# A change to a kernel

A Trainium2 kernel in Tile. Each change is traced through the code before it is run; then its result is given, and at the end why.

## The inputs

From the reference program:

~~~python
kernel_name = 'mk_adaln_attn_ffn_d1_seqx_r4_d3fd16'
~~~

The reference program's inputs, by name, type and shape:

~~~text
x: float32 [4, 512, 512]
fside_BxSxS_0: float32 [4, 512, 512]
cond_512: float32 [4, 128]
L0_cond_w: float32 [512]
L0_cond_u: float32 [512]
L0_attn_W_qkvz: float32 [12288, 512]
L0_attn_W_ba: float32 [64, 512]
L0_attn_conv_w: float32 [8192, 4]
L0_attn_dt_bias: float32 [32]
L0_attn_A_log: float32 [32]
L0_attn_norm_w: float32 [128]
L0_attn_W_out: float32 [512, 4096]
L0_cond2_w: float32 [512]
L0_cond2_u: float32 [512]
L0_ffn_weight: float32 [512, 512]
L0_ffn_bias: float32 [512]
~~~

## The kernel

This version passes the check below. Parts that the changes do not touch are left out, as marked.

~~~python
from contextlib import ExitStack
import concourse.bass as bass
import concourse.tile as tile
from concourse import mybir
from concourse.masks import make_identity
from concourse._compat import with_exitstack
F32 = mybir.dt.float32
I32 = mybir.dt.int32
AF = mybir.ActivationFunctionType
ALU = mybir.AluOpType
AX = mybir.AxisListType
PSUM = bass.MemoryType.PSUM
P = 128
# ... lines 14 to 20 stand in the diff
    shape[axis] = n
    return ap.to_broadcast(shape)
def backwards(ap):
    (ps, pn), (fs, fn) = ap.ap
    return bass.AP(ap.tensor, ap.offset + fs * (fn - 1), [[ps, pn], [-fs, fn]])
@with_exitstack
def kernel_body(
    ctx: ExitStack,
    tc: tile.TileContext,
    x: bass.AP,
    fside: bass.AP,
    cond: bass.AP,
# ... lines 33 to 46 left out
):
    nc = tc.nc
    B, S, D = x.shape
    HV = A_log.shape[0]
    HQ = HV // 2
    HD = norm_w.shape[0]
    KT = D // P
    NC = S // P
# ... lines 55 to 62 left out
    V, A, G, T, Q = (InOrder(e) for e in (nc.vector, nc.scalar, nc.gpsimd, nc.tensor, nc.sync))
    NB = P // BS
    NM = 2 * NC
    NU = B * HQ
    const = ctx.enter_context(tc.tile_pool(name="const", bufs=1))
    dram = ctx.enter_context(tc.tile_pool(name="dram", bufs=1, space=bass.MemoryType.DRAM))
    pp = ctx.enter_context(tc.tile_pool(name="pp", bufs=1, space=PSUM))
    banks = {"pp": 2, "pj": 3, "inv": 1, "st": 2}
    def bank(tag, name):
        return pp.tile([P, 512], F32, tag=tag, name=name, bufs=banks[tag])
    ident = const.tile([P, P], F32, name="ident")
# ... lines 74 to 90 left out
    for what, op in (("d", ALU.is_gt), ("t", ALU.is_ge)):
# ... lines 92 to 100 left out
    for i in range(2):
        t = const.tile([P, NM, P], F32, name=f"inv_t{i}")
        G.memset(t, 0.0)
        inv_t.append(t)
        t = const.tile([2 * BS, NM, 3 * BS], F32, name=f"inv_n{i}")
        G.memset(t, 0.0)
        inv_n.append(t)
    wu = const.tile([P, 4, KT], F32, name="wu")
    for n, v in enumerate((w1, w2, u1, u2)):
        Q.dma_start(out=wu[:, n, :], in_=v.rearrange("(n p) -> p n", p=P))
    alog = const.tile([P, HV], F32, name="alog")
    Q.dma_start(out=alog, in_=A_log.partition_broadcast(P))
    dtb = const.tile([P, HV], F32, name="dtb")
# ... lines 114 to 140 stand in the diff
    wosc = dram.tile([HQ, 2, P, D], F32, name="wosc")
    NG = (NU + GROUP - 1) // GROUP
    gsc = dram.tile([B, HQ, NC * 2 * P], F32, name="gsc")
    blocks_m = dram.tile([NG, GROUP, NB, NM, BS, BS], F32, name="blocks_m")
    blocks_n = dram.tile([NG, GROUP, NB, NM, BS, BS], F32, name="blocks_n")
    blocks_t = dram.tile([NG, GROUP, NB, NM, BS, BS], F32, name="blocks_t")
# ... lines 147 to 153 stand in the diff
        sp = main.enter_context(tc.tile_pool(name="sp", bufs=1))
        u1p = main.enter_context(tc.tile_pool(name="u1", bufs=1))
        u2p = main.enter_context(tc.tile_pool(name="u2", bufs=2))
        sm = main.enter_context(tc.tile_pool(name="sm", bufs=4))
        xT, cT, beta, gsum, eg = {}, {}, {}, {}, {}
# ... lines 159 to 164 stand in the diff
        ps = bank("pj", "ps_wba")
        for k in range(KT):
            T.transpose(
                ps[:, k * 2 * HV : (k + 1) * 2 * HV], wba_raw[:, k * P : (k + 1) * P],
                ident[: 2 * HV, : 2 * HV],
            )
        A.copy(wbaT.rearrange("p k o -> p (k o)"), ps[:, : KT * 2 * HV])
        cw = wp.tile([P, 4 * HQ, 4], F32, name="cw")
        Q.dma_start(out=cw, in_=conv_w.rearrange("(n p) k -> p n k", p=P))
        def load_slice(w, what):
            raw = ld.tile([P, NC, P], F32, tag="raw", name=f"raw_{what}_{w['name']}")
            src = {"k": fside, "x": x}[what]
            d = slice(w["cb"] * P, (w["cb"] + 1) * P)
            Q.dma_start(out=raw, in_=src[w["b"], :, d].rearrange("(c p) d -> p c d", p=P))
            w["raw_" + what] = raw
        def turn_slice(w, what):
            ps = w["ps_" + what] = bank("pj", f"ps_{what}_{w['name']}")
            for c in range(NC):
                T.transpose(ps[:, c * P : (c + 1) * P], w["raw_" + what][:, c, :], ident)
        def wkv_start(n, b, cb, homes=None):
            w = {"n": n, "b": b, "cb": cb, "name": f"{n}_{b}_{cb}"}
            def tile_of(what):
                pool, tag = (homes or {}).get(what, (wkp, what))
                return pool.tile([P, S], F32, tag=tag, name=f"{what}_{w['name']}")
            w["tile"] = tile_of
            if n == 0 and cb == 0:
                xT[b] = bp.tile([P, KT, S], F32, tag="xT", name=f"xT_{b}")
                cT[b] = bp.tile([P, KT, S], F32, tag="cT", name=f"cT_{b}")
            return w
# ... lines 194 to 196 left out
        def wkv_bound(w):
            n, cb, k = w["n"], w["cb"], w["k"]
            w["ek"] = w["tile"]("ek")
            V.tensor_scalar_min(w["ek"], k, 30.0)
            w["d"] = w["tile"]("d")
            V.tensor_scalar(w["d"], k, wu[:, 2 + n, cb : cb + 1], 30.0, ALU.add, ALU.min)
        def wkv_exp(w):
            A.activation(w["ek"], w["ek"], AF.Exp)
            A.activation(w["d"], w["d"], AF.Exp)
        def wkv_x(w):
            if w["n"] == 0:
                b, cb = w["b"], w["cb"]
                A.activation(cT[b][:, cb], w["ps_x"], AF.Exp, scale=-1.0)
                A.copy(xT[b][:, cb], w["ps_x"])
        def wkv_mix(w):
            w["ekv"] = w["tile"]("ekv")
            G.tensor_tensor(w["ekv"], w["ek"], w["k"], ALU.mult)
            G.tensor_tensor(w["d"], w["d"], w["ek"], ALU.subtract)
        def wkv_scan(w, what, back):
            n, b, cb = w["n"], w["b"], w["cb"]
            dec = decay[:, n, cb, b : b + 1].to_broadcast([P, S])
            src = w["ek" if what == "d" else "ekv"]
# ... lines 219 to 244 left out
            V.scalar_tensor_tensor(dst, num, scale[:, b : b + 1], w["df"], ALU.mult, ALU.mult)
            if n == 1:
                Q.dma_start(out=base2[b, cb], in_=num)
        def gates_product(g):
            b = g["b"]
            ps = bank("pj", f"ps_ba_{b}")
            ba = ps[:, : NC * 2 * HV].rearrange("p (c o) -> p c o", c=NC)
            for c in range(NC):
                for k in range(KT):
                    T.matmul(
                        ba[:, c, :], lhsT=cT[b][:, k, c * P : (c + 1) * P],
                        rhs=wbaT[:, k, :], start=(k == 0), stop=(k == KT - 1),
                    )
            g["ba"] = ps[:, : NC * 2 * HV].rearrange("p (c q f r) -> p c q f r", c=NC, f=2, r=2)
# ... lines 259 to 275 left out
        def gates_series(g):
# ... lines 277 to 292 left out
        def gates_sum(g):
            n = NC * HV
            ps = g["ps"] = bank("pj", f"ps_g_{g['b']}")
            flat = g["y"].rearrange("p c h -> p (c h)")
            for i, lhsT in enumerate((tri_le, tri_gt, ones)):
                T.matmul(ps[:, i * n : (i + 1) * n], lhsT=lhsT, rhs=flat, start=True, stop=True)
        def gates_keep(g):
            b, n, ps = g["b"], NC * HV, g["ps"]
            eg[b] = bp.tile([P, 3, NC, HV], F32, tag="eg", name=f"eg_{b}")
            A.activation(eg[b].rearrange("p a c h -> p (a c h)"), ps[:, : 3 * n], AF.Exp)
            gsum[b] = bp.tile([P, 2, NC, HV], F32, tag="gsum", name=f"gsum_{b}")
            sums = gsum[b].rearrange("p s c h -> p s (c h)")
            A.copy(sums[:, 0], ps[:, :n])
            V.tensor_scalar_mul(sums[:, 1], ps[:, :n], -1.0)
            g["flat"] = wkp.tile([P, S], F32, tag="ekv", name=f"sp_f_{b}")
            V.tensor_copy(
                g["flat"][:, :n].rearrange("p (q c r) -> p q c r", q=HQ, c=NC),
                gsum[b][:, 0].rearrange("p c (q r) -> p q c r", r=2),
            )
        def gates_turn(g):
            g["pt"] = bank("pj", f"ps_gt_{g['b']}")
            T.transpose(g["pt"][: NC * HV, :P], g["flat"][:, : NC * HV], ident)
        def gates_rows(g):
            b, n = g["b"], NC * HV
# ... lines 317 to 326 stand in the diff
            u[f"w{r}"] = w
            part = u[f"wpart{r}"] = w[:, :, P:] if r == 5 else w[:, :, :P]
            if b:
                Q.dma_start(out=part, in_=wsc[hq, r].rearrange("p (k o) -> p k o", k=KT))
                return
            raw = u[f"wraw{r}"] = ld.tile([P, D], F32, tag="raw", name=f"wraw_{n}_{r}")
            row = hq * SLAB + r * P
            Q.dma_start(out=raw, in_=W_qkvz[row : row + P, :])
        def slab_turn(n, r):
            b, hq, u = unit(n)
            if b == 0:
                ps = u[f"wps{r}"] = bank("pj", f"ps_w_{n}_{r}")
                for k in range(KT):
                    T.transpose(
                        ps[:, k * P : (k + 1) * P], u[f"wraw{r}"][:, k * P : (k + 1) * P], ident
                    )
        def slab_end(n, r):
            b, hq, u = unit(n)
            if b == 0:
                part = u[f"wpart{r}"]
                A.copy(part, u[f"wps{r}"].rearrange("p (k o) -> p k o", k=KT))
                if B > 1:
                    Q.dma_start(out=wsc[hq, r].rearrange("p (k o) -> p k o", k=KT), in_=part)
        def out_start(n, h):
# ... lines 351 to 355 left out
            raw = u[f"woraw{h}"] = ld.tile([P, KT, P], F32, tag="raw", name=f"woraw_{n}_{h}")
            f = (2 * hq + h) * HD
            Q.dma_start(out=raw, in_=W_out[:, f : f + HD].rearrange("(n p) f -> p n f", p=P))
        def out_turn(n, h):
# ... lines 360 to 364 left out
        def out_end(n, h):
# ... lines 366 to 370 left out
        def project(n, r, half):
            b, hq, u = unit(n)
            if half == 0:
                u[f"pp{r}"] = bank("pp", f"ps_p_{n}_{r}")
            for k in (2 * half, 2 * half + 1):
                T.matmul(
                    u[f"pp{r}"], lhsT=u[f"w{r}"][:, k, :], rhs=cT[b][:, k, :], start=(k == 0),
                    stop=(k == KT - 1),
                )
        def tap(n, r, back):
            b, hq, u = unit(n)
            blk = (hq, HQ + hq, 2 * HQ + 2 * hq, 2 * HQ + 2 * hq + 1)[r]
            ps = u[f"pp{r}"]
            if back == 0:
                u[f"y{r}"] = y = u2p.tile([P, S], F32, tag="y", name=f"y_{n}_{r}")
                A.activation(y, ps, AF.Copy, scale=cw[:, blk, 3:4])
                return
            y = u[f"y{r}"]
            V.scalar_tensor_tensor(
                y[:, back:], ps[:, : S - back], cw[:, blk, 3 - back : 4 - back], y[:, back:],
                ALU.mult, ALU.add,
            )
        def taps(n, r):
            for back in (1, 2, 3):
# ... lines 395 to 401 stand in the diff
            b, hq, u = unit(n)
            sq = u[f"sq{r}"] = u2p.tile([P, S], F32, tag="y", name=f"sq_{n}_{r}")
            A.activation(sq, u[f"x{r}"], AF.Square)
        def norms(n, r):
            b, hq, u = unit(n)
            ps = bank("pj", f"pss_{n}_{r}")
            u[f"pss{r}"] = ps[:, :NC]
            for c in range(NC):
                T.matmul(
                    ps[:, c : c + 1], lhsT=u[f"sq{r}"][:, c * P : (c + 1) * P],
                    rhs=ones[:, 0:1], start=True, stop=True,
                )
        def root_start(v, n, name):
            y = sm.tile([P, n], F32, tag=f"rs_y{n}", name=f"rs_y_{name}")
            t = sm.tile([P, n], F32, tag=f"rs_t{n}", name=f"rs_t_{name}")
            V.tensor_single_scalar(t.bitcast(I32), v.bitcast(I32), 1, ALU.logical_shift_right)
            V.tensor_scalar(
                y.bitcast(I32), t.bitcast(I32), -1.0, float(0x5F3759DF), ALU.mult, ALU.add
            )
            return v, y, t
        def root(v, y, t):
            for _ in range(3):
                G.tensor_tensor(t, y, y, ALU.mult)
                G.tensor_tensor(t, t, v, ALU.mult)
                G.tensor_scalar(t, t, -0.5, 1.5, ALU.mult, ALU.add)
                G.tensor_tensor(y, y, t, ALU.mult)
        def gap_load(n, what):
            b, hq, u = unit(n)
            pool, tag = {"d": (mp, "M"), "t": (u2p, "at")}[what]
            dk = u[what] = pool.tile([P, NM, P], F32, tag=tag, name=f"dk{what}_{n}")
            Q.dma_start(
                out=dk.rearrange("p m t -> p (m t)"), in_=gsc[b, hq].partition_broadcast(P)
            )
        def gap_mask(n, what):
            dk = units[n][what]
            G.tensor_tensor(dk, dk, bc(far[what], 1, NM), ALU.add)
        def gap_exp(n, what, part):
            b, hq, u = unit(n)
            dk = u[what]
            sign = 0 if what == "d" else 1
            for m in range(part * NM // 2, (part + 1) * NM // 2):
                A.activation(
                    dk[:, m, :], dk[:, m, :], AF.Exp, scale=2.0 * sign - 1.0,
                    bias=gsum[b][:, sign, m // 2, 2 * hq + m % 2 : 2 * hq + m % 2 + 1],
                )
        def key_norm(n):
            b, hq, u = unit(n)
# ... lines 449 to 470 stand in the diff
        def key_matrix(n, part):
            b, hq, u = unit(n)
            M = u["d"]
            for c in (2 * part, 2 * part + 1):
                for h in range(2):
                    m = 2 * c + h
                    V.scalar_tensor_tensor(
                        M[:, m, :], u["kk"][:, c, :], u["nbr"][:, c, h : h + 1], M[:, m, :],
                        ALU.mult, ALU.mult,
                    )
        def key_blocks(n):
            M = units[n]["d"]
            g, i = divmod(n, GROUP)
            for d in range(NB):
                at = slice(d * BS, (d + 1) * BS)
                Q.dma_start(
                    out=blocks_m[g, i, d].rearrange("m i j -> i m j"), in_=M[at, :, at]
                )
        ROWS = "u d m i j -> (u d m) (i j)"
        group = {}
        def group_size(g):
            return min(GROUP, NU - g * GROUP) * NB * NM
        def group_load(g):
            size = group_size(g)
            L = group[g] = sp.tile([P, BS, BS], F32, tag="L", name=f"L_{g}")
# ... lines 496 to 512 stand in the diff
            A.copy(Lt[:size], L[:size].rearrange("p i j -> p j i"))
            for there, t in ((blocks_n, L), (blocks_t, Lt)):
                Q.dma_start(
                    out=there[g].rearrange(ROWS)[:size],
                    in_=t[:size].rearrange("p i j -> p (i j)"),
                )
        b0, b1, b2, b3 = (slice(d * BS, (d + 1) * BS) for d in range(NB))
        lo, hi = slice(0, 2 * BS), slice(2 * BS, 4 * BS)
        def inverse_load(n):
# ... lines 522 to 533 left out
        def by_matrix(name):
            return bank("inv", name).rearrange("p (m t) -> p m t", m=NM)
        def inverse_1(n):
            b, hq, u = unit(n)
            M, Tt = u["d"], u["Tt"]
            ps = u["i"] = by_matrix(f"ps_i_{n}")
            for to, up, dn in ((b0, b0, b1), (b1, b2, b3)):
                for m in range(NM):
                    T.matmul(
                        ps[to, m, :BS], lhsT=M[dn, m, up], rhs=Tt[dn, m, dn], start=True, stop=True
# ... lines 544 to 550 stand in the diff
            Tn, nv = u["Tn"], u["nv"]
            ps = u["i"] = by_matrix(f"ps_j_{n}")
            for to, at, col in ((b0, b0, b0), (b2, b1, b2)):
                for m in range(NM):
                    T.matmul(
                        ps[to, m, :BS], lhsT=Tn[at, m, col], rhs=nv[at, m, :], start=True, stop=True
                    )
            for m in range(NM):
                T.matmul(
                    ps[b1, m, :BS], lhsT=nv[b0, m, :], rhs=Tn[b0, m, b0], start=True, stop=True
                )
        def inverse_2_end(n):
# ... lines 563 to 567 left out
        def inverse_3(n):
# ... lines 569 to 575 left out
        def inverse_3_end(n):
# ... lines 577 to 589 left out
        def turn(n, r):
# ... lines 591 to 595 left out
        def turn_end(n, r):
            b, hq, u = unit(n)
            ps = u[f"turn{r}"]
            if r == 1:
                kt = u["kt"] = u1p.tile([P, NC, P], F32, tag="kt", name=f"kt_{n}")
                A.copy(kt.rearrange("p c d -> p (c d)"), ps)
                return
            if r == 2:
                u["vb"] = u2p.tile([P, NC, 2, HD], F32, tag="vb", name=f"vb_{n}")
            for c in range(NC):
                A.activation(
                    u["vb"][:, c, r - 2, :], ps[:, c * P : (c + 1) * P], AF.Copy,
                    scale=u["br"][:, c, r - 2 : r - 1],
# ... lines 609 to 615 stand in the diff
        def queries_end(n, part):
            b, hq, u = unit(n)
            two = u["t"][:, 4 * part : 4 * part + 4].rearrange("p (c h) t -> p c h t", c=2)
            V.tensor_tensor(two, bc(u["kq"][:, 2 * part : 2 * part + 2], 2, 2), two, ALU.mult)
        def query_norm(n):
            b, hq, u = unit(n)
            u["qe"] = sm.tile([P, NC], F32, tag="qe", name=f"qe_{n}")
            V.tensor_scalar(
                u["qe"], u["pss0"], HD * EPS, float(HD) * HD * EPS * EPS, ALU.mult, ALU.add
            )
        def z_product(n, j, half):
# ... lines 627 to 636 left out
        def z_silu(n, j):
            b, hq, u = unit(n)
            if j == 0:
                u["nz"] = u1p.tile([P, NC, 2, HD], F32, tag="nz", name=f"nz_{n}")
# ... lines 641 to 643 left out
        def factor(n, what, c, h):
            b, hq, _ = unit(n)
            return eg[b][:, what, c, 2 * hq + h : 2 * hq + h + 1]
        def chunk_r(n, c):
# ... lines 648 to 660 left out
        def chunk_q_end(n, c):
# ... lines 662 to 676 left out
        def chunk_w_end(n, c):
# ... lines 678 to 686 left out
        def chunk_t(n, c):
# ... lines 688 to 699 left out
        def chunk_t_end(n, c):
# ... lines 701 to 704 left out
            if c < NC - 1:
                new = u2p.tile([P, 2, HD], F32, tag="state", name=f"state_{n}_{c}")
                if c:
                    for h in range(2):
                        V.scalar_tensor_tensor(
                            new[:, h, :], u["state"][:, h, :], factor(n, 2, c, h),
                            u["pst"][:, h, :], ALU.mult, ALU.add,
                        )
                else:
                    V.tensor_copy(new, u["pst"][:, 0:2, :])
                u["state"] = new
            if c:
                V.tensor_tensor(u["o"][:, c], u["po"][:, 0:2, :], u["qs"], ALU.add)
            else:
                V.tensor_copy(u["o"][:, c], u["po"][:, 0:2, :])
# ... lines 720 to 726 stand in the diff
        def out_norm(n):
            b, hq, u = unit(n)
            V.scalar_tensor_tensor(u["ms"], u["ms"], 1.0 / HD, bc(u["qe"], 2, 2), ALU.mult, ALU.add)
            u["oroot"] = root_start(u["ms"].rearrange("p c h -> p (c h)"), 2 * NC, f"o_{n}")
        def out_root(n):
            root(*units[n]["oroot"])
        def out_scale(n, h):
# ... lines 734 to 745 left out
        def head_end(n, h):
            b, hq, u = unit(n)
            if h == 0:
                u["hT"] = u1p.tile([P, 2, S], F32, tag="hT", name=f"hT_{n}")
            A.copy(u["hT"][:, h, :], u["ps_h"])
        def out_product(n, db):
            b, hq, u = unit(n)
            ps = u[f"out{db}"] = bank("pj", f"ps_out_{n}_{db}")
            for h in range(2):
                T.matmul(
                    ps, lhsT=u[f"wo{h}"][:, db * P : (db + 1) * P], rhs=u["hT"][:, h, :],
                    start=(h == 0), stop=(h == 1),
                )
        def out_add(n, db):
            b, hq, u = unit(n)
            V.tensor_tensor(xT[b][:, db], xT[b][:, db], u[f"out{db}"], ALU.add)
            if db == KT - 1:
                if hq == HQ - 1:
                    Q.dma_start(out=x1[b], in_=xT.pop(b))
                del units[n]
# ... lines 766 to 898 stand in the diff
                inverse_load(1)
                for f, *rest in later:
                    f(rest[0], *rest[1:])
    with tc.tile_pool(name="fin", bufs=1) as fin, tc.tile_pool(name="fin2", bufs=2) as fin2:
        bias = fin.tile([1, D], F32, name="bias")
        nc.sync.dma_start(out=bias, in_=ffn_b.unsqueeze(0))
        bwT = fin.tile([P, KT, D], F32, name="bwT")
        for n in range(KT):
            w = fin2.tile([P, D], F32, tag="fw", name=f"fw_{n}")
            nc.sync.dma_start(out=w, in_=ffn_w[n * P : (n + 1) * P, :])
            ab = fin2.tile([P, D], F32, tag="fa", name=f"fa_{n}")
# ... lines 910 to 923 left out
            cb_ = fin2.tile([P, KT, S], F32, tag="cb", name=f"cb_{b}")
# ... lines 925 to 956 left out
    arrays, args = {}, []
# ... lines 958 to 961 left out
    for i, (shape, dtype) in enumerate(_OUTS):
# ... lines 963 to 969 left out
~~~

## The check

Each version is built for the chip and then run in the instruction-level simulator with its race detector on. The run must end, and the outputs must be finite and agree with the reference within bounds. A version can fail by a data race, a semaphore race, a deadlock, NaN or inf, wrong values, a read of memory that it has not written, or a refusal by the build. The simulator fills memory that was never written with NaN and refuses most reads of bytes that still belong to an earlier tile. Tile gives a tile its slot at its first write; tiles of one tag take their slots in the order in which the code first writes them, while other ready work may be reordered; a deadlock over slots is found when the kernel is built.

## Change 1, to the kernel above

~~~diff
--- before.py
+++ after.py
@@ -14,7 +14,7 @@
 EPS = 1e-6
 BS = 32
 GROUP = 4
-AHEAD = 5
+AHEAD = 6
 def bc(ap, axis, n):
     ap = ap.unsqueeze(axis)
     shape = list(ap.shape)
@@ -114,27 +114,6 @@
     Q.dma_start(out=dtb, in_=dt_bias.partition_broadcast(P))
     nw = const.tile([P, 1], F32, name="nw")
     Q.dma_start(out=nw, in_=norm_w.rearrange("(p o) -> p o", o=1))
-    tf = const.tile([P, B], F32, name="tf")
-    with tc.tile_pool(name="tcond", bufs=1) as tp:
-        tcond = tp.tile([P, B, cond.shape[1]], F32, name="tcond")
-        Q.dma_start(out=tcond, in_=cond.partition_broadcast(P))
-        V.tensor_reduce(tf, tcond, AX.X, ALU.add)
-    A.activation(tf, tf, AF.Exp, scale=-1.0)
-    V.tensor_scalar_add(tf, tf, 1.0)
-    V.reciprocal(tf, tf)
-    half_tf = const.tile([P, B], F32, name="half_tf")
-    V.tensor_scalar(half_tf, tf, 0.5, 0.5, ALU.mult, ALU.add)
-    scale = const.tile([P, B], F32, name="scale")
-    V.tensor_scalar(scale, tf, 0.2, 0.8, ALU.mult, ALU.add)
-    ew = const.tile([P, 2, KT], F32, name="ew")
-    A.activation(ew, wu[:, 0:2, :], AF.Exp)
-    A.activation(ew, ew, AF.Exp, scale=-1.0)
-    decay = const.tile([P, 2, KT, B], F32, name="decay")
-    for n in range(2):
-        V.tensor_tensor(decay[:, n], bc(ew[:, n, :], 2, B), bc(half_tf, 1, KT), ALU.mult)
-    nea = const.tile([P, HV], F32, name="nea")
-    A.activation(nea, alog, AF.Exp)
-    V.tensor_scalar_mul(nea, nea, -1.0)
     base2 = dram.tile([B, KT, P, S], F32, name="base2")
     x1 = dram.tile([B, P, KT, S], F32, name="x1")
     wsc = dram.tile([HQ, SLAB // P, P, KT * P], F32, name="wsc")
@@ -147,7 +126,7 @@
     with ExitStack() as main:
         bp = main.enter_context(tc.tile_pool(name="bp", bufs=2))
         wkp = main.enter_context(tc.tile_pool(name="wk", bufs=1))
-        ld = main.enter_context(tc.tile_pool(name="ld", bufs=3))
+        ld = main.enter_context(tc.tile_pool(name="ld", bufs=4))
         wp = main.enter_context(tc.tile_pool(name="wp", bufs=1))
         kp = main.enter_context(tc.tile_pool(name="kp", bufs=AHEAD + 2))
         mp = main.enter_context(tc.tile_pool(name="mp", bufs=AHEAD + 1))
@@ -159,6 +138,40 @@
         units = {}
         def unit(n):
             return (*divmod(n, HQ), units.setdefault(n, {}))
+        first_raw = {}
+        for cb in range(KT):
+            for what, src in (("k", fside), ("x", x)):
+                if what == "k":
+                    raw = ld.tile([P, NC, P], F32, tag="raw", name=f"raw_k_first_{cb}")
+                else:
+                    pool, tag = (u2p, "y") if cb < 2 else (u1p, "kt" if cb == 2 else "v")
+                    raw = pool.tile([P, NC, P], F32, tag=tag, name=f"raw_x_first_{cb}")
+                A.dma_start(
+                    out=raw,
+                    in_=src[0, :, cb * P : (cb + 1) * P].rearrange("(c p) d -> p c d", p=P),
+                )
+                first_raw[what, cb] = raw
+        tf = const.tile([P, B], F32, name="tf")
+        with tc.tile_pool(name="tcond", bufs=1) as tp:
+            tcond = tp.tile([P, B, cond.shape[1]], F32, name="tcond")
+            Q.dma_start(out=tcond, in_=cond.partition_broadcast(P))
+            V.tensor_reduce(tf, tcond, AX.X, ALU.add)
+        A.activation(tf, tf, AF.Exp, scale=-1.0)
+        V.tensor_scalar_add(tf, tf, 1.0)
+        V.reciprocal(tf, tf)
+        half_tf = const.tile([P, B], F32, name="half_tf")
+        V.tensor_scalar(half_tf, tf, 0.5, 0.5, ALU.mult, ALU.add)
+        scale = const.tile([P, B], F32, name="scale")
+        V.tensor_scalar(scale, tf, 0.2, 0.8, ALU.mult, ALU.add)
+        ew = const.tile([P, 2, KT], F32, name="ew")
+        A.activation(ew, wu[:, 0:2, :], AF.Exp)
+        A.activation(ew, ew, AF.Exp, scale=-1.0)
+        decay = const.tile([P, 2, KT, B], F32, name="decay")
+        for n in range(2):
+            V.tensor_tensor(decay[:, n], bc(ew[:, n, :], 2, B), bc(half_tf, 1, KT), ALU.mult)
+        nea = const.tile([P, HV], F32, name="nea")
+        A.activation(nea, alog, AF.Exp)
+        V.tensor_scalar_mul(nea, nea, -1.0)
         wba_raw = ld.tile([2 * HV, D], F32, tag="raw", name="wba_raw")
         Q.dma_start(out=wba_raw, in_=W_ba)
         wbaT = wp.tile([P, KT, 2 * HV], F32, name="wbaT")
@@ -317,10 +330,12 @@
             rows = wkp.tile([P, S], F32, tag="d", name=f"sp_r_{b}")
             A.copy(rows[:n, :P], g["pt"][:n, :P])
             Q.dma_start(out=gsc[b].rearrange("q (x t) -> (q x) t", t=P), in_=rows[:n, :P])
-        def slab_start(n, r):
-            b, hq, u = unit(n)
-            tag, bufs = {0: ("wx", 3), 1: ("wk", 2), 2: ("wx", 3), 3: ("wx", 3)}.get(r, ("wz", 1))
-            if r == 5:
+        def slab_start(n, r, home=None):
+            b, hq, u = unit(n)
+            tag, bufs = {0: ("wx", 3), 1: ("wk", 1), 2: ("wx", 3), 3: ("wx", 3)}.get(r, ("wz", 1))
+            if home is not None:
+                w = home.rearrange("p (k o) -> p k o", k=KT)
+            elif r == 5:
                 w = u["w4"]
             else:
                 w = wp.tile([P, KT, (2 if r == 4 else 1) * P], F32, tag=tag, bufs=bufs, name=f"w_{n}_{r}")
@@ -395,7 +410,7 @@
                 tap(n, r, back)
         def silu(n, r):
             b, hq, u = unit(n)
-            pool, tag = {0: (u2p, "q"), 1: (kp, "k"), 2: (u2p, "v"), 3: (u2p, "v")}[r]
+            pool, tag = {0: (u2p, "q"), 1: (kp, "k"), 2: (u1p, "v"), 3: (u1p, "v")}[r]
             u[f"x{r}"] = pool.tile([P, S], F32, tag=tag, name=f"{tag}_{n}_{r}")
             A.activation(u[f"x{r}"], u[f"y{r}"], AF.Silu)
         def square(n, r):
@@ -449,22 +464,24 @@
             kn = sm.tile([P, NC], F32, tag="kn", name=f"kn_{n}")
             V.tensor_scalar_add(kn, u["pss1"], HD * EPS)
             u["kroot"] = root_start(kn, NC, f"k_{n}")
+            u["rk"] = u["kroot"][1]
         def key_root(n):
+            root(*units[n]["kroot"])
+            key_factors(n)
+        def key_factors(n):
             b, hq, u = unit(n)
             hs = slice(2 * hq, 2 * hq + 2)
-            root(*u["kroot"])
-            rk = u["kroot"][1]
+            rk = u["rk"]
             br = u["br"] = kp.tile([P, NC, 2], F32, tag="br", name=f"br_{n}")
             G.tensor_tensor(br, beta[b][:, :, hs], bc(rk, 2, 2), ALU.mult)
-            nrk = u["kroot"][2]
-            G.tensor_scalar(nrk, rk, -1.0, None, ALU.mult)
-            nbr = u["nbr"] = sm.tile([P, NC, 2], F32, tag="nbr", name=f"nbr_{n}")
-            G.tensor_tensor(nbr, br, bc(nrk, 2, 2), ALU.mult)
+            nbr = u["nbr"] = kp.tile([P, NC, 2], F32, tag="nbr", name=f"nbr_{n}")
+            G.tensor_tensor(nbr, br, bc(rk, 2, 2), ALU.mult)
+            G.tensor_scalar(nbr, nbr, -1.0, None, ALU.mult)
             nbe = u["nbe"] = kp.tile([P, NC, 2], F32, tag="nbe", name=f"nbe_{n}")
             G.tensor_tensor(nbe, nbr, eg[b][:, 0, :, hs], ALU.mult)
         def key_pairs(n):
             b, hq, u = unit(n)
-            ps = u["kk"] = bank("pj", f"ps_kk_{n}").rearrange("p (c t) -> p c t", t=P)
+            ps = u["kk"] = bank("inv", f"ps_kk_{n}").rearrange("p (c t) -> p c t", t=P)
             for c in range(NC):
                 k = u["x1"][:, c * P : (c + 1) * P]
                 T.matmul(ps[:, c], lhsT=k, rhs=k, start=True, stop=True)
@@ -496,17 +513,17 @@
             Q.dma_start(
                 out=L[:size].rearrange("p i j -> p (i j)"), in_=blocks_m[g].rearrange(ROWS)[:size]
             )
-        def group_step(g, j):
+        def group_step(g, j, E=G):
             size, L = group_size(g), group[g]
             left = BS - 1 - j
             t = sp.tile([P, BS * BS // 4], F32, tag="t", name=f"t_{g}_{j}")
             t = t[:, : left * j].rearrange("p (i j) -> p i j", j=j)
-            G.tensor_tensor(
+            E.tensor_tensor(
                 t[:size], bc(L[:size, j + 1 :, j], 2, j), bc(L[:size, j, :j], 1, left), ALU.mult
             )
-            G.tensor_tensor(L[:size, j + 1 :, :j], L[:size, j + 1 :, :j], t[:size], ALU.add)
+            E.tensor_tensor(L[:size, j + 1 :, :j], L[:size, j + 1 :, :j], t[:size], ALU.add)
             if j == BS - 2:
-                G.memset(L.rearrange("p i j -> p (i j)")[:size, :: BS + 1], 1.0)
+                E.memset(L.rearrange("p i j -> p (i j)")[:size, :: BS + 1], 1.0)
         def group_end(g):
             size, L = group_size(g), group.pop(g)
             Lt = sp.tile([P, BS, BS], F32, tag="Lt", name=f"Lt_{g}")
@@ -544,7 +561,7 @@
                     )
         def inverse_1_end(n):
             b, hq, u = unit(n)
-            u["nv"] = u2p.tile([2 * BS, NM, BS], F32, tag="nv", name=f"nv_{n}")
+            u["nv"] = u1p.tile([2 * BS, NM, BS], F32, tag="nv", name=f"nv_{n}")
             V.tensor_copy(u["nv"], u["i"][lo, :, :BS])
         def inverse_2(n):
             b, hq, u = unit(n)
@@ -609,7 +626,7 @@
                 )
         def queries(n):
             b, hq, u = unit(n)
-            ps = u["kq"] = bank("pj", f"ps_kq_{n}").rearrange("p (c t) -> p c t", t=P)
+            ps = u["kq"] = bank("inv", f"ps_kq_{n}").rearrange("p (c t) -> p c t", t=P)
             for c in range(NC):
                 tok = slice(c * P, (c + 1) * P)
                 T.matmul(ps[:, c], lhsT=u["x1"][:, tok], rhs=u["x0"][:, tok], start=True, stop=True)
@@ -720,7 +737,7 @@
         def chunk_squares(n, c):
             b, hq, u = unit(n)
             for h in range(2):
-                junk = u2p.tile([P, HD], F32, tag="junk", name=f"junk_{n}_{c}_{h}")
+                junk = u1p.tile([P, HD], F32, tag="junk", name=f"junk_{n}_{c}_{h}")
                 A.activation(
                     junk, u["o"][:, c, h, :], AF.Square, accum_out=u["ms"][:, c, h : h + 1]
                 )
@@ -766,133 +783,237 @@
         K, F, C, O, W = AHEAD, 0, -1, -2, -3
         plan = [
             [(chunk_w, C, 0), (out_product, W, 0), (z_silu, O, 1), (chunk_w_end, C, 0),
-             (queries_end, C, 1), (gap_mask, K, "d"), (out_norm, O), (out_root, O), ("load",),
-             ("wkv", load_slice, "k")],
+             (queries_end, C, 1), (gap_mask, K, "d"), (out_norm, O), (out_root, O), ("load",)],
             [(out_product, W, 1), ("gate", gates_product), (gap_exp, K, "d", 0), (out_add, W, 0),
              (gap_mask, F, "t"), (slab_start, F, 2)],
             [(chunk_t, C, 0), (inverse_1, F), ("wkv", turn_slice, "k"), (out_add, W, 1),
-             (chunk_t_end, C, 0), ("gate", gates_exp), (gap_exp, K, "d", 1), ("sub", 1, 2)],
+             (chunk_t_end, C, 0), ("gate", gates_exp), (gap_exp, K, "d", 1), ("sub", 1, 21)],
             [(slab_turn, K, 1), (out_product, W, 2), (out_product, W, 3), ("wkv", wkv_copy),
              (inverse_1_end, F), (out_scale, O, 0), (gap_exp, F, "t", 0), (chunk_squares, C, 0),
-             ("gate", gates_series), ("sub", 3, 4), ("wkv", load_slice, "x")],
-            [(chunk_r, C, 1), (inverse_2, F), ("gate", gates_sum), (out_add, W, 2),
+             ("gate", gates_series), ("wkv", load_slice, "x"), ("sub", 2, 22)],
+            [(chunk_r, C, 1), (inverse_2, F), (out_add, W, 2),
              (chunk_r_end, C, 1), (out_add, W, 3), (slab_end, K, 1), (chunk_q_end, C, 1),
-             (gap_exp, F, "t", 1), ("sub", 5, 6)],
+             (gap_exp, F, "t", 1), ("sub", 3, 23)],
             [(project, K, 1, 0), (head_turn, O, 0), (slab_turn, F, 2), ("wkv", turn_slice, "x"),
-             ("gate", gates_keep), (inverse_2_end, F), (out_scale, O, 1), ("wkv", wkv_bound),
-             ("sub", 7, 8)],
-            [(chunk_w, C, 1), (project, K, 1, 1), ("gate", gates_turn), (chunk_w_end, C, 1),
-             (head_end, O, 0), (slab_end, F, 2), ("wkv", wkv_exp), ("wkv", wkv_x), ("sub", 9, 10),
-             (slab_start, F, 3)],
+             (inverse_2_end, F), (out_scale, O, 1), ("wkv", wkv_bound), ("sub", 4, 24)],
+            [(chunk_w, C, 1), (project, K, 1, 1), ("gate", gates_sum), (chunk_w_end, C, 1),
+             (head_end, O, 0), (slab_end, F, 2), ("wkv", wkv_exp), ("wkv", wkv_x),
+             (slab_start, F, 3), ("sub", 5, 25)],
             [(project, F, 2, 0), (head_turn, O, 1), (tap, K, 1, 0), (taps, K, 1),
-             ("gate", gates_rows), ("wkv", wkv_mix), ("sub", 11, 12)],
-            [(chunk_t, C, 1), (inverse_3, F), (chunk_t_end, C, 1), (head_end, O, 1), (silu, K, 1),
-             ("wkv", wkv_scan, "d", False), ("sub", 13, 14), (slab_start, F, 0)],
-            [(project, F, 2, 1), (slab_turn, F, 3), (inverse_3_end, F), ("wkv", wkv_scan, "d", True),
-             (square, K, 1), (chunk_squares, C, 1), ("sub", 15, 16)],
+             ("gate", gates_keep), ("wkv", wkv_mix), ("sub", 6, 26)],
+            [(chunk_t, C, 1), (inverse_3, F), ("gate", gates_turn), (chunk_t_end, C, 1), (head_end, O, 1), (silu, K, 1),
+             ("wkv", wkv_scan, "d", False), (slab_start, F, 0), ("sub", 7, 27)],
+            [(project, F, 2, 1), (slab_turn, F, 3), ("gate", gates_rows), (inverse_3_end, F), ("wkv", wkv_scan, "d", True),
+             (square, K, 1), (chunk_squares, C, 1), ("sub", 8, 28)],
             [(chunk_r, C, 2), (inverse_4, F), (tap, F, 2, 0), (slab_end, F, 3), (tap, F, 2, 1),
              (chunk_r_end, C, 2), (tap, F, 2, 2), (tap, F, 2, 3), (chunk_q_end, C, 2),
-             ("wkv", wkv_sum, "d"), ("sub", 17, 18), (slab_start, C, 4), (slab_start, C, 5)],
+             ("wkv", wkv_sum, "d"), (slab_start, C, 4), (slab_start, C, 5), ("sub", 9, 29)],
             [(project, F, 3, 0), (norms, K, 1), (slab_turn, F, 0), (inverse_4_end, F), (silu, F, 2),
-             ("wkv", wkv_scan, "n", False), ("sub", 19, 20)],
+             ("wkv", wkv_scan, "n", False), ("sub", 10, 30)],
             [(chunk_w, C, 2), (project, F, 3, 1), (chunk_w_end, C, 2), (key_norm, K), (key_root, K),
-             (slab_end, F, 0), ("wkv", wkv_scan, "n", True), ("sub", 21, 22)],
-            [(project, F, 0, 0), (turn, F, 2), (tap, F, 3, 0), (taps, F, 3), ("wkv", wkv_sum, "n"),
-             ("sub", 23, 24), (out_start, O, 0)],
+             (slab_end, F, 0), ("wkv", wkv_scan, "n", True), ("sub", 11, None)],
+            [(project, F, 0, 0), (turn, F, 2), (tap, F, 3, 0), (taps, F, 3), ("store",), ("wkv", wkv_sum, "n"), (out_start, O, 0), ("sub", 12, None)],
             [(chunk_t, C, 2), (slab_turn, C, 4), (chunk_t_end, C, 2), (silu, F, 3),
-             (turn_end, F, 2), ("wkv", wkv_under), ("sub", 25, 26)],
+             (turn_end, F, 2), ("soon", load_slice, "k"), ("wkv", wkv_under), ("sub", 13, None)],
             [(project, F, 0, 1), (turn, F, 1), (slab_turn, C, 5), (slab_end, C, 4),
-             (chunk_squares, C, 2), ("wkv", wkv_over), ("sub", 27, 28), (out_start, O, 1)],
+             (chunk_squares, C, 2), ("wkv", wkv_over), (out_start, O, 1), ("sub", 14, None)],
             [(chunk_r, C, 3), (key_pairs, K), (tap, F, 0, 0), (slab_end, C, 5), (turn_end, F, 1),
              (tap, F, 0, 1), (chunk_r_end, C, 3), (tap, F, 0, 2), (tap, F, 0, 3),
-             (chunk_q_end, C, 3), ("sub", 29, 30)],
-            [(z_product, C, 0, 0), (turn, F, 3), (key_matrix, K, 0), (silu, F, 0)],
+             (chunk_q_end, C, 3), ("sub", 15, None)],
+            [(z_product, C, 0, 0), (turn, F, 3), (key_matrix, K, 0), (silu, F, 0), ("sub", 16, None)],
             [(chunk_w, C, 3), (z_product, C, 0, 1), (out_turn, O, 0), (chunk_w_end, C, 3),
-             (turn_end, F, 3), (square, F, 0), (key_matrix, K, 1), ("wkv", wkv_end), ("store",),
-             (gap_load, K + 1, "d"), (slab_start, K + 1, 1)],
-            [(z_product, C, 1, 0), (out_turn, O, 1), (out_end, O, 0), (key_blocks, K)],
+             (turn_end, F, 3), (square, F, 0), (key_matrix, K, 1), ("wkv", wkv_end),
+             (gap_load, K + 1, "d"), (slab_start, K + 1, 1), ("sub", 17, None)],
+            [(z_product, C, 1, 0), (out_turn, O, 1), (out_end, O, 0), (key_blocks, K), ("sub", 18, None)],
             [(chunk_t, C, 3), (norms, F, 0), (queries, F), (z_silu, C, 0), (out_end, O, 1),
-             (inverse_load, F + 1)],
+             (inverse_load, F + 1), ("sub", 19, None)],
             [(z_product, C, 1, 1), (chunk_t_end, C, 3), (query_norm, F), (queries_end, F, 0),
-             (chunk_squares, C, 3), (gap_load, F + 1, "t")],
+             (chunk_squares, C, 3), (gap_load, F + 1, "t"), ("sub", 20, None)],
         ]
         INVERSE = (
             inverse_1, inverse_1_end, inverse_2, inverse_2_end, inverse_3, inverse_3_end,
             inverse_4, inverse_4_end,
         )
         EXTRA = {
-            2: (0, 0), 4: (0, 1), 5: (0, 2), 6: (0, 3), 9: (1, 0), 10: (1, 1), 12: (1, 2), 13: (1, 3),
+            3: (0, 0), 4: (0, 1), 5: (0, 2), 7: (0, 3), 9: (1, 0), 11: (1, 1), 12: (1, 2), 13: (1, 3),
         }
         GATES = 8
-        spread = {
-            "k": (u2p, "q"), "ekv": (u2p, "q"), "ek": (u2p, "v"), "d": (u2p, "v"), "f": (u2p, "y"),
-            "b": (u1p, "kt"),
-        }
-        stages = [s[1:] for line in plan for s in line if s[0] == "wkv"]
+        lent = []
+        for pool, tag, count, shape in (
+            (mp, "M", AHEAD + 1, [P, NM, P]), (u2p, "at", 2, [P, NM, P]),
+            (u2p, "o", 2, [P, NC, 2, HD]), (u2p, "vb", 2, [P, NC, 2, HD]),
+        ):
+            for i in range(count):
+                t = pool.tile(shape, F32, tag=tag, name=f"lent_{tag}_{i}")
+                flat = t.rearrange("p m t -> p (m t)" if len(shape) == 3 else "p c h d -> p (c h d)")
+                lent += [flat[:, :S], flat[:, S : 2 * S]]
+        for tag in ("f", "b"):
+            lent.append(wkp.tile([P, S], F32, tag=tag, name=f"lent_{tag}"))
+        lent.reverse()
+        homes = []
+        for pool, tag, shape in ((u1p, "nz", [P, NC, 2, HD]), (u1p, "hT", [P, 2, S])):
+            t = pool.tile(shape, F32, tag=tag, name=f"lent_{tag}")
+            flat = t.rearrange("p a s -> p (a s)" if len(shape) == 3 else "p c h d -> p (c h d)")
+            homes += [flat[:, :S], flat[:, S : 2 * S]]
+        for i in range(2):
+            homes.append(u2p.tile([P, S], F32, tag="q", name=f"lent_q_{i}"))
+        def first_turn(w):
+            for what, tag in (("k", "pj"), ("x", "pp")):
+                ps = w["ps_" + what] = bank(tag, f"ps_{what}_first_{w['cb']}")
+                for c in range(NC):
+                    T.transpose(
+                        ps[:, c * P : (c + 1) * P], first_raw[what, w["cb"]][:, c, :], ident
+                    )
+        def first_bound(w):
+            cb, ps = w["cb"], w["ps_k"]
+            for what in ("k", "ek", "d", "ekv", "df", "db", "nb"):
+                w[what] = lent.pop()
+            w["nf"] = w["ek"]
+            V.tensor_scalar_min(w["ek"], ps, 30.0)
+            V.tensor_scalar(w["d"], ps, wu[:, 2, cb : cb + 1], 30.0, ALU.add, ALU.min)
+            A.copy(w["k"], ps)
+        def first_scan(w, what):
+            dec = decay[:, 0, w["cb"], 0:1].to_broadcast([P, S])
+            src = w["ek" if what == "d" else "ekv"]
+            V.tensor_tensor_scan(w[what + "f"], dec, src, 0.0, ALU.mult, ALU.add)
+            V.tensor_tensor_scan(
+                backwards(w[what + "b"]), dec, backwards(src), 0.0, ALU.mult, ALU.add
+            )
+        def first_mix(w):
+            G.tensor_tensor(w["ekv"], w["ek"], w["k"], ALU.mult)
+            G.tensor_tensor(w["d"], w["d"], w["ek"], ALU.subtract)
+            G.tensor_tensor(w["k"], w["d"], w["k"], ALU.mult)
+        def first_sum(w, what):
+            ps = w["sum_" + what] = bank("st", f"ps_{what}_first_{w['cb']}")
+            parts = (w["d" if what == "d" else "k"], w[what + "f"], w[what + "b"])
+            for i, part in enumerate(parts):
+                T.matmul(ps, lhsT=ident, rhs=part, start=(i == 0), stop=(i == 2))
+        def first_end(w):
+            cb, den = w["cb"], w["df"]
+            V.tensor_scalar_max(den, w["sum_d"], 1e-8)
+            e = cT[0][:, cb]
+            V.scalar_tensor_tensor(den, e, 1.0, den, ALU.add, ALU.mult)
+            V.reciprocal(den, den)
+            V.scalar_tensor_tensor(e, w["sum_n"], scale[:, 0:1], den, ALU.mult, ALU.mult)
         work = []
+        stages = (
+            first_turn, first_bound, wkv_exp, wkv_x, first_mix, (first_scan, "d"), (first_sum, "d"),
+            (first_scan, "n"), (first_sum, "n"), first_end,
+        )
         for cb in range(KT):
-            w = wkv_start(0, 0, cb, spread if cb % 2 else None)
-            for i, (f, *args) in enumerate(stages):
-                work.append((i + cb * len(stages) // 2, cb, f, w, args))
-        for _, _, f, w, args in sorted(work, key=lambda s: s[:2]):
+            w = wkv_start(0, 0, cb)
+            for i, f in enumerate(stages):
+                work.append((i + 4 * cb, cb, f, w))
+        turned = 0
+        for i, (_, cb, f, w) in enumerate(sorted(work, key=lambda s: s[:2])):
+            f, *args = f if isinstance(f, tuple) else (f,)
             f(w, *args)
+            if i % 6 == 5 and turned < AHEAD:
+                if turned == 0:
+                    for n in range(AHEAD):
+                        if n < 2:
+                            slab_start(n, 1, homes[n])
+                if turned + 2 < AHEAD:
+                    slab_start(turned + 2, 1, homes[turned + 2])
+                slab_turn(turned, 1)
+                slab_end(turned, 1)
+                turned += 1
+        for n in range(turned, AHEAD):
+            slab_turn(n, 1)
+            slab_end(n, 1)
         g = {"b": 0}
-        for line in plan:
-            for s in line:
-                if s[0] == "gate":
-                    s[1](g)
-        early = [
-            (f, *args) for shift in (K + 1, K) for line in plan for f, *rest in line
-            if not isinstance(f, str) and rest[0] == shift for args in (rest[1:],)
-        ]
-        work = [
-            (i + 5 * n, n, f, args) for n in range(AHEAD) for i, (f, *args) in enumerate(early)
-        ]
-        for _, n, f, args in sorted(work, key=lambda s: s[:2]):
-            f(n, *args)
-        for f, *args in early:
-            if f in (gap_load, slab_start, gap_mask):
-                f(AHEAD, *args)
+        def first_key(n):
+            project(n, 1, 0)
+            project(n, 1, 1)
+        def first_conv(n):
+            tap(n, 1, 0)
+            taps(n, 1)
+        kn = kp.tile([P, AHEAD * NC], F32, tag="kn", bufs=1, name="kn_first")
+        def first_norm(n):
+            silu(n, 1)
+            square(n, 1)
+            norms(n, 1)
+            V.tensor_scalar_add(kn[:, n * NC : (n + 1) * NC], units[n]["pss1"], HD * EPS)
+        gates_product(g)
+        first_key(0)
+        gates_exp(g)
+        first_key(1)
+        first_conv(0)
+        gates_series(g)
+        gates_sum(g)
+        first_key(2)
+        first_conv(1)
+        gates_keep(g)
+        gates_turn(g)
+        gates_rows(g)
+        for n in range(AHEAD + 1):
+            gap_load(n, "d")
         gap_load(0, "t")
-        gap_mask(0, "t")
-        group_load(0)
-        for j in range(1, BS - 1):
-            group_step(0, j)
+        slab_start(AHEAD, 1)
+        first_norm(0)
+        for n in range(2, AHEAD):
+            first_conv(n)
+            if n + 1 < AHEAD:
+                first_key(n + 1)
+            first_norm(n - 1)
+        first_norm(AHEAD - 1)
+        many = root_start(kn, AHEAD * NC, "first")
+        root(*many)
+        for n in range(AHEAD):
+            units[n]["rk"] = many[1][:, n * NC : (n + 1) * NC]
+            key_factors(n)
+            gap_mask(n, "d")
+            gap_exp(n, "d", 0)
+            gap_exp(n, "d", 1)
+            key_pairs(n)
+            key_matrix(n, 0)
+            key_matrix(n, 1)
+            key_blocks(n)
+            if n == GROUP - 1:
+                group_load(0)
+        extras = {}
+        def extra(i):
+            b, hq = divmod(i, HQ)
+            if i not in extras and hq in EXTRA and i < NU:
+                n, cb = EXTRA[hq]
+                if b + (n == 0) < B:
+                    extras[i] = wkv_start(n, b + (n == 0), cb)
+            return extras.get(i)
         for i in range(NU - W):
             b, hq = divmod(i, HQ)
-            w = g = None
-            if hq in EXTRA and i < NU:
-                n, cb = EXTRA[hq]
-                if b + (n == 0) < B:
-                    w = wkv_start(n, b + (n == 0), cb)
-            if hq == GATES and b + 1 < B:
-                g = {"b": b + 1}
-            s = i + 1 if i else -1
-            s = s // GROUP if s > 0 and s % GROUP == 0 and s < NU else None
+            w, soon = extra(i), extra(i + 1)
+            g = {"b": b + 1} if hq == GATES and b + 1 < B else None
+            s, half = (i + 2) // GROUP, (i + 2) % GROUP
+            s = s if s and half < 2 and s * GROUP < NU else None
             later = []
-            for line in plan:
+            for slot, line in enumerate(plan):
                 for f, *rest in line:
                     if f == "wkv":
                         if w:
                             rest[0](w, *rest[1:])
+                    elif f == "soon":
+                        if soon:
+                            rest[0](soon, *rest[1:])
                     elif f == "gate":
                         if g:
                             rest[0](g)
                     elif f == "load":
-                        if s is not None:
+                        if s is not None and half == 0:
                             group_load(s)
                     elif f == "sub":
-                        if s is not None:
-                            for j in rest:
-                                group_step(s, j)
+                        if s is not None and rest[half] is not None:
+                            group_step(s, rest[half])
                     elif f == "store":
-                        if s is not None:
+                        if s is not None and half == 1:
                             group_end(s)
                     elif 0 <= i + rest[0] < NU:
                         if i == 0 and (f in INVERSE or f == gap_load and rest[0] > K):
                             later.append((f, *rest))
-                        elif i or f not in (gap_mask, inverse_load):
+                        elif i or f != inverse_load:
                             f(i + rest[0], *rest[1:])
+                if i == 0 and slot == 16:
+                    for j in range(1, BS - 1):
+                        group_step(0, j, V)
             if i == 0:
                 group_end(0)
                 inverse_load(0)
~~~

### Trace

1. The diff, hunk by hunk.
 - `AHEAD` goes from 5 to 6: `kp` has 8 buffers, `mp` 7.
 - The `tf`, `scale`, `decay`, `nea` block moves down, behind the opening of `main`'s pools.
 - `ld` goes from 3 to 4 buffers. It carries tag `raw`.
 - New `first_raw` loads on the Activation queue: k slices in `ld` tag `raw`, x slices in `u2p` `y` and `u1p` `kt`, `v`. They stand before `wba_raw`.
 - `slab_start` gains `home`; tag `wk` drops to 1 buffer.
 - `silu` 2 and 3 use `u1p` `v`, one slot.
 - `key_root` is split; `nbr` moves to `kp`; `key_pairs` and `queries` take bank `inv`.
 - `group_step` gains an engine argument; `nv` and `junk` move to `u1p`.
 - The plan is reworked: gates, `sub` over two iterations, `soon`.
 - The prologue is rewritten: `lent` and `homes` tiles, `first_*` stages, one batched root.

2. How many k slices are there? `project` uses `k in (2 * half, 2 * half + 1)` for halves 0 and 1 and stops at `KT - 1`, and `out_product` is called with db 0 to 3. So KT = 4 and D = 512. `first_product`-style work aside, the loop `for cb in range(KT)` makes four tiles `raw_k_first_0` to `raw_k_first_3`, all `ld.tile(..., tag="raw")`, each written at once by `A.dma_start`. (No function called `first_product` exists; the consumers are `first_turn` and what follows it.)

3. Slots of `raw` by hand. `ld` has `bufs=4`.
 - cb = 0: slot 0, `raw_k_first_0`.
 - cb = 1: slot 1.
 - cb = 2: slot 2.
 - cb = 3: slot 3, `raw_k_first_3`.
 The x slices go elsewhere: cb 0 and 1 to the two `y` slots, cb 2 to `kt`, cb 3 to `v`. The ring `raw` is therefore full after this loop.

4. The next tile of that tag is `wba_raw = ld.tile([2 * HV, D], F32, tag="raw", name="wba_raw")`, first written by `Q.dma_start(out=wba_raw, in_=W_ba)`. It is the fifth. Its write needs one of the k slices to be released. Which line reads a k slice last? Only `first_turn`: `T.transpose(ps[...], first_raw[what, w["cb"]][:, c, :], ident)`. The `first_raw` entries have no other printed reader.

5. Can `first_turn` run before `wba_raw` is loaded? In the code, the transposes of `wba_raw` into `ps = bank("pj", "ps_wba")` stand right after the load, far ahead of the loop over `work` which calls `first_turn`. Both go through `T`, made by `InOrder(e)`. The class body is left out, so its name alone is not leaned on.

6. The PSUM tag decides independently. `first_turn` for cb 0 takes `bank("pj", "ps_k_first_0")`. The tag `pj` has 3 banks, yet tiles of one tag are first written in code order: `ps_wba` is first written by the transpose of `wba_raw`, and `ps_k_first_0` only after it. Every k slice is read by a transpose into a later `pj` bank. So no transpose of a k slice may go before the first transpose of `wba_raw`.

7. The cycle is then closed. `wba_raw`'s DMA waits for a release of `raw_k_first_c`. That release waits for `first_turn`'s transposes. Those wait behind the first write of `ps_wba`. That write reads `wba_raw`, which its DMA has not filled. Three free banks do not help, because the order of first writes binds. Could `wba_raw` be first written ahead of a k slice? The same rule on tag `raw` says no: the `first_raw` loop comes first in the code. In the version before, `wba_raw` was the first printed tile of `raw`, ahead of the slices and slabs, and no such cycle stood there.

8. The remaining places, briefly. `lent`: 7 `M` tiles, 2 `at`, 2 `o`, 2 `vb` give 26 halves, plus `f` and `b` makes 28. `first_bound` pops 7 for each of 4 cb, 28 in all. The list is exactly consumed, and the names in `w` are written before `first_scan` and `first_sum` read them.

9. `homes`: `nz` 2 halves, `hT` 2 halves, 2 `q`, six in all for AHEAD = 6. In the batch, `n < 2` start together at `turned == 0` and `turned + 2` follows up to 5. Each is written by `slab_end` before `first_key(n)`.

10. One slot for `v`: does `silu(F, 3)` overwrite x2 too early? `turn(F, 2)` stands at line 13 of the plan and `silu(F, 3)` at line 14, so x2's read precedes in code. `wk` with one buffer: `project(K, 1, 1)` is at line 6 and `slab_start(K + 1, 1)` at line 18, which leaves one slab alive.

11. The `sub` steps: half 0 covers 1 to 20, half 1 covers 21 to 30 with None after, and BS - 2 = 30 is last. For i = 2, s = 1 and group 1 holds units 4 to 7; `key_blocks` of unit 7 was issued at i = 1. `group_end(1)` runs at i = 3, line 13, before `inverse_load` of unit 4 at line 20. The order holds.

12. The moved constants: `tf`, `decay` and `scale` are written ahead of `first_scan` and `first_end`, and `nea` ahead of the prologue's gate calls. `alog` and `wu` are loaded higher up. Nothing is read before its writer.

13. Weighing. The later places traced close in the printed lines. The cycle of steps 3 to 7 does not depend on timing: four slots, four unreleased slices, and a fifth tile whose consumer must go ahead of theirs. It should be met when slots are given out during the build, before any simulated instruction, so a deadlock over `raw` is the forecast.

Verdict before the run: it deadlocks (chance of passing: 4 in 100).

### Result

The version deadlocked.

~~~text
DeadlockException: Deadlock detected!
Tile wba_raw_183 (needed by I-184, InstDMACopy from kernel.py::62) is waiting for a slot of tag 'raw' of pool 'ld' (bufs=4); all of that tag's slots are held by raw_k_first_0_143, raw_k_first_1_147, raw_k_first_2_151, raw_k_first_3_155.
If the tiles on a line above must be live at the same time, raise bufs= for their tag or give some of them another tag.
  line 1086, in kernel: with _tile.TileContext(nc) as tc:
~~~

## Trying a fix

Steps 3 to 7 found it: `wba_raw_183` waits while `raw_k_first_0_143` to `raw_k_first_3_155` hold `raw`'s 4 slots. Load `wba_raw` first. Likely a like cycle: `queries(0)` holds the one `inv` bank until `queries_end(0, 1)`, behind deferred `inverse_1(0)`; use `pj`.

~~~diff
--- before.py
+++ after.py
@@ -139,4 +139,6 @@
         def unit(n):
             return (*divmod(n, HQ), units.setdefault(n, {}))
+        wba_raw = ld.tile([2 * HV, D], F32, tag="raw", name="wba_raw")
+        Q.dma_start(out=wba_raw, in_=W_ba)
         first_raw = {}
         for cb in range(KT):
@@ -173,6 +175,4 @@
         A.activation(nea, alog, AF.Exp)
         V.tensor_scalar_mul(nea, nea, -1.0)
-        wba_raw = ld.tile([2 * HV, D], F32, tag="raw", name="wba_raw")
-        Q.dma_start(out=wba_raw, in_=W_ba)
         wbaT = wp.tile([P, KT, 2 * HV], F32, name="wbaT")
         ps = bank("pj", "ps_wba")
@@ -627,5 +627,5 @@
         def queries(n):
             b, hq, u = unit(n)
-            ps = u["kq"] = bank("inv", f"ps_kq_{n}").rearrange("p (c t) -> p c t", t=P)
+            ps = u["kq"] = bank("inv" if n else "pj", f"ps_kq_{n}").rearrange("p (c t) -> p c t", t=P)
             for c in range(NC):
                 tok = slice(c * P, (c + 1) * P)
~~~

`wba_raw` now takes the first slot, and its transposes come before every slice's, so `raw_k_first_3` can follow into a released slot. Unit 0's queries hold one of three `pj` banks, leaving `inv` to the deferred inverse. No space is added. The remaining risk is another slot cycle in the rewritten prologue, or SBUF space with `tcond` opened above the main pools; the printed counts close by hand. Chance of passing: 73 in 100.

The patched version passed the check.

The run confirms both hunks together, in the simulator and not on a chip. Moving the load cures the cycle; in exchange `raw_k_first_3` must wait for the transposes of `wba_raw`. The `queries` hunk was never tested alone, so the second cycle is unproven; it rests on a guess at the left-out `InOrder` body, and it returns unit 0's queries to `pj`.

## Why change 1 failed

Tiles of one tag are first written in code order. The rule is the stated one for Tile, and here it binds on `raw` and on `pj` at once. Before the change no `first_raw` loop stood ahead of `wba_raw`: its load was the first printed write of `raw`, and its transposes, the readers that release its slot, followed directly.

On a chip. The build stops while the instructions are being ordered, so no program exists and nothing reaches a chip.

The trace in hindsight. The forecast was right. Steps 3 to 7 decided it: the slot count, and the order of first writes in `pj`.

Step 5 rightly set aside the unprinted `InOrder` body.

Step 13 covers only what was traced. `queries` moved to the single `inv` bank was not: at `i == 0`, `later` calls `inverse_1(0)` before `queries_end` reads the rest of `ps_kq_0`. If `InOrder` keeps code order on `V`, `inverse_1_end(0)` stands ahead of that read and a second slot cycle follows. The patched version takes unit 0's queries from `pj`, so its pass does not show whether that cycle existed.

To carry over. When loads are hoisted ahead of another tile of the same pool tag, count the slots they hold and find their last readers. If no slot is left and every one of those readers must come after the waiting load, as when it writes a tile of a tag whose earlier tile depends on that load, the build deadlocks.
